# A change to a kernel

A Trainium2 kernel in raw Bass. Each change is traced through the code before it is run; then its result is given, and at the end why.

## The inputs

The reference program's inputs, by name, type and shape:

~~~text
x: float32 [2, 1024, 256]
ctx_512: float32 [2, 77, 128]
g_xattn: float32 [2]
g_ffn: float32 [2]
L0_xattn_Wq: float32 [256, 256]
L0_xattn_bq: float32 [256]
L0_xattn_Wk: float32 [128, 256]
L0_xattn_bk: float32 [256]
L0_xattn_Wv: float32 [128, 256]
L0_xattn_bv: float32 [256]
L0_ffn_w1: float32 [256, 1024]
L0_ffn_b1: float32 [1024]
L0_ffn_w2: float32 [1024, 256]
L0_ffn_b2: float32 [256]
L1_xattn_Wq: float32 [256, 256]
L1_xattn_bq: float32 [256]
L1_xattn_Wk: float32 [128, 256]
L1_xattn_bk: float32 [256]
L1_xattn_Wv: float32 [128, 256]
L1_xattn_bv: float32 [256]
L1_xattn_Wo: float32 [256, 256]
L1_xattn_bo: float32 [256]
L1_ffn_wg: float32 [256, 8]
L1_ffn_w1: float32 [8, 256, 1024]
L1_ffn_b1: float32 [8, 1024]
L1_ffn_w2: float32 [8, 1024, 256]
L1_ffn_b2: float32 [8, 256]
~~~

## The kernel

This version passes the check below. Parts that the changes do not touch are left out, as marked.

~~~python
from contextlib import ExitStack
import concourse.bass as bass
from concourse import mybir
F32 = mybir.dt.float32
F32R = mybir.dt.float32r
BF16 = mybir.dt.bfloat16
I32 = mybir.dt.int32
U32 = mybir.dt.uint32
ALU = mybir.AluOpType
ACT = mybir.ActivationFunctionType
AX_X = mybir.AxisListType.X
P = 128
GRID8 = 1.5 * 2.0 ** 15
GRID2 = 1.5 * 2.0 ** 21
GRID0 = 1.5 * 2.0 ** 23
STEP = 0.25
# ... lines 17 to 22 stand in the diff
def flamingo_gated_two_layers(nc, x, ctx_512, g_xattn, g_ffn,
                              Wq0, bq0, Wk0, bk0, Wv0, bv0, w1_0, b1_0, w2_0, b2_0,
                              Wq1, bq1, Wk1, bk1, Wv1, bv1, Wo1, bo1, wg, w1, b1, w2, b2, out):
    B, S, D = x.shape
    KEYS, CD = ctx_512.shape[1:]
    FF = w1_0.shape[1]
    NE = wg.shape[1]
    TOK = B * S
    NT = TOK // P
    NC = NT // 4
    KD = D // P
    PAIRS = FF // (2 * P)
    HEADS, HD = 16, D // 16
    HH = HEADS // KD
    HK = HH * KEYS
    KJ = -(-HK // P)
    CAP = 2 * TOK // NE
    SLOT_TILES = NE * CAP // P
    KP = KEYS + 1
    NB_PAIRS = NC * PAIRS
# ... lines 43 to 47 left out
    normed_rows = nc.dram_tensor("normed_rows", [TOK, D], F32).ap()
    normed_tiles = normed_rows.rearrange("(t p) d -> p t d", p=P)
    with ExitStack() as ctx:
        def sb(name, shape, dt=F32):
            return ctx.enter_context(nc.sbuf_tensor(name, shape, dt))
        def sem(name):
            return ctx.enter_context(nc.semaphore(name))
        xr = sb("residual", [P, NT, D])
# ... lines 56 to 58 left out
        xn = sb("xn", [P, 2, 4, D])
# ... lines 60 to 63 left out
        tmp = sb("tmp", [P, 8192])
        kv = sb("kv", [P, 2 * 2 * HK])
        Vblk = sb("Vblk", [P, KJ, 4, P + HH])
# ... lines 67 to 70 left out
        wg_hi = sb("wg_hi", [P, KD, NE], F32R)
        wg_lo = sb("wg_lo", [P, KD, NE], F32R)
# ... lines 73 to 76 left out
        ident = sb("ident", [P, P])
# ... lines 78 to 81 left out
        tg = sb("tg", [P, 4])
        minus_half = sb("minus_half", [P, 4])
        st = sb("st", [P, 2, 4, 6])
# ... lines 85 to 87 left out
        slot_gate = sb("slot_gate", [P, SLOT_TILES])
        src_idx = sb("src_idx", [P, SLOT_TILES], I32)
        dst_idx = sb("dst_idx", [P, SLOT_TILES], I32)
        small = sb("small", [P, 64])
        PS = ctx.enter_context(nc.psum_tensor("PS", [P, 8, 512], F32))
        B1_0, B1, BK0, BQ0, BQ1, BK1 = 0, 8, 8 + 8 * NE, 10 + 8 * NE, 12 + 8 * NE, 14 + 8 * NE
        def view(a, *shape):
            n = 1
            for s in shape:
                n *= s
            v = tmp[:, a:a + n]
            names = " ".join(f"d{i}" for i in range(len(shape)))
            if len(shape) == 1:
                return v
            return v.rearrange(f"p ({names}) -> p {names}", **{f"d{i}": s for i, s in enumerate(shape)})
# ... lines 103 to 136 left out
        aB = view(0, 2, 2, 512)
        kB = view(2048, 2, 2, 512)
# ... lines 139 to 181 stand in the diff
        tD = view(4096, 4, D)
        T = PS[:, 0:2, :]
        H = PS[:, 2:6, :].rearrange("p (s f) n -> p s f n", s=2)
        O = PS[:, 6:8, :].rearrange("p b (t d) -> p (b t) d", d=D)
        SA = PS[:, 2, 0:4 * KP].rearrange("p (t n) -> p t n", t=4)
# ... lines 187 to 192 stand in the diff
        x_loaded = [sem(f"x_loaded{c}") for c in range(NC)]
        setup_loaded = sem("setup_loaded")
# ... lines 195 to 207 left out
        xn_ready = sem("xn_ready")
        xn_saved = [sem(f"xn_saved{s}") for s in range(2)]
        tr_ready = sem("tr_ready")
        xhi_ready = sem("xhi_ready")
        xlo_ready = sem("xlo_ready")
# ... lines 213 to 227 left out
        hT_used = sem("hT_used")
# ... lines 229 to 233 left out
        q_copied = sem("q_copied")
        c_scores = sem("c_scores")
        c_shift = sem("c_shift")
        c_exp = sem("c_exp")
# ... lines 238 to 240 left out
        c_copB = sem("c_copB")
        c_pv = sem("c_pv")
        c_conc = sem("c_conc")
        c_ctr = sem("c_ctr")
        c_ctcopied = sem("c_ctcopied")
        c_wo = sem("c_wo")
# ... lines 247 to 253 stand in the diff
        rt_hot = sem("rt_hot")
        rt_slots = sem("rt_slots")
# ... lines 256 to 265 stand in the diff
            elif stage == 1:
                eng.wait_ge(x1_ready, 4 * (c + 1))
            elif stage == 2:
                eng.wait_ge(x2_ready, c + 1)
# ... lines 270 to 276 stand in the diff
                eng.wait_ge(hid_ready, PAIRS * (c + 1))
# ... lines 278 to 284 stand in the diff
        N_SETUP = 18
        @block.sync
        def _(sp):
            def load(dst, src):
                sp.dma_start(dst, src).then_inc(setup_loaded, 16)
            sp.dma_start(xr[:, 0:4, :], xf[:, 0:4, :]).then_inc(x_loaded[0], 16)
# ... lines 291 to 308 left out
            sp.dma_start(wo[:, :, :], Wo1.rearrange("(k p) e -> p k e", p=P)).then_inc(late_loaded, 16)
            sp.dma_start(b2_bc[:, :], b2_0.partition_broadcast(P)).then_inc(late_loaded, 16)
            sp.dma_start(bo_bc[:, :], bo1.partition_broadcast(P)).then_inc(late_loaded, 16)
            def load_unit(u):
                p = u % PAIRS
                a, b = (w1_0, w2_0) if u < PAIRS else (w1[u // PAIRS - 1], w2[u // PAIRS - 1])
                if u >= 2:
                    sp.wait_ge(w_hi_ready, u - 1)
                    sp.wait_ge(w_lo_ready, u - 1)
                dst = w_raw[:, u % 2, :, :, :]
                sp.dma_start(dst[:, 0, :, :],
                             a.rearrange("(k p) f -> p k f", p=P)[:, :, 256 * p:256 * p + 256]
                             ).then_inc(raw_loaded[u % 2], 16)
# ... lines 322 to 338 stand in the diff
        def _(pool):
            def link(ins, n=[0]):
                n[0] += 1
                ins.then_inc(pool_chain, 1)
                pool.wait_ge(pool_chain, n[0])
            pool.memset(minus_half[:, :], -0.5).then_inc(consts_made, 1)
            link(pool.memset(ident[:, :], 0.0))
            pool.affine_select(out=ident[:, :], in_=ident[:, :], compare_op=ALU.not_equal, fill=1.0,
                               base=0, pattern=[[-1, P]], channel_multiplier=1).then_inc(consts_made, 1)
            pool.memset(ones_row[:, :], 1.0).then_inc(consts_made, 1)
            link(pool.memset(headmask, 1.0))
            link(pool.affine_select(out=headmask, in_=headmask, compare_op=ALU.is_ge, fill=0.0,
                                    base=0, pattern=[[-HD, HH]], channel_multiplier=1))
            pool.affine_select(out=headmask, in_=headmask, compare_op=ALU.is_ge, fill=0.0,
                               base=HD - 1, pattern=[[HD, HH]], channel_multiplier=-1).then_inc(consts_made, 1)
            link(pool.memset(rowmask, 1.0))
            link(pool.affine_select(out=rowmask, in_=rowmask, compare_op=ALU.is_ge, fill=0.0,
                                    base=0, pattern=[[P, KJ], [-KEYS, HH]], channel_multiplier=1))
            pool.affine_select(out=rowmask, in_=rowmask, compare_op=ALU.is_ge, fill=0.0,
                               base=KEYS - 1, pattern=[[-P, KJ], [KEYS, HH]],
                               channel_multiplier=-1).then_inc(consts_made, 1)
            pool.memset(ones_bf[:, :], 1.0).then_inc(consts_made, 1)
            link(pool.memset(tri[:, :], 1.0))
            pool.affine_select(out=tri[:, :], in_=tri[:, :], compare_op=ALU.is_ge, fill=0.0,
                               base=-1, pattern=[[1, P]], channel_multiplier=-1).then_inc(consts_made, 1)
            pool.wait_ge(consts_made, 7)
            def power(r):
                pool.wait_ge(var_ready, r + 1)
                pool.tensor_tensor(rstd[:, r % 2, :], ve[:, r % 2, :], minus_half[:, :],
                                   ALU.pow).then_inc(rstd_ready, 1)
            def low_parts(u):
                pool.wait_ge(w_hi_ready, u + 1)
                pool.tensor_tensor(w_lo[:, u % RING, :, :, :].rearrange("p a b c -> p (a b c)"),
                                   w_raw[:, u % 2, :, :, :].rearrange("p a b c -> p (a b c)"),
                                   w_hi[:, u % RING, :, :, :].rearrange("p a b c -> p (a b c)").bitcast(F32),
                                   ALU.subtract).then_inc(w_lo_ready, 1)
# ... lines 375 to 378 left out
            for g in range(NB_PAIRS + 1):
                if g < NB_PAIRS:
                    pool.wait_ge(gelu_ready, 2 * (g + 1))
                    pool.tensor_tensor(g1B[:, g % 2, :, :], g0B[:, g % 2, :, :], g1B[:, g % 2, :, :],
                                       ALU.subtract).then_inc(slope_ready, 1)
                    if g % PAIRS == 1:
                        power(NC + g // PAIRS + 1)
                if g >= 1:
                    k = g - 1
                    pool.wait_ge(hhi_ready, k + 1)
                    if k >= 4:
# ... lines 390 to 414 stand in the diff
                    pool.indirect_dma_start(xn[:, e % 2, j, :], None, normed_rows,
                                            bass.IndirectOffsetOnAxis(ap=src_idx[:, a:a + 1].bitcast(U32), axis=0),
                                            bounds_check=TOK - 1, oob_is_err=False).then_inc(gathered[e % 2], 16)
# ... lines 418 to 437 left out
        def _(act):
            def link(ins, n=[0]):
                n[0] += 1
                ins.then_inc(act_chain, 1)
                act.wait_ge(act_chain, n[0])
            def x_hi(r):
                act.wait_ge(tr_ready, r + 1)
                if r >= 2:
                    round_used(act, r - 2)
                act.activation(xT_hi[:, r % 2, :, :], T, ACT.Copy).then_inc(xhi_ready, 1)
            def high_parts(u):
                act.wait_ge(raw_loaded[u % 2], 32 * (u // 2 + 1))
                if u >= RING:
                    v = u - RING
                    last = NB_PAIRS if v < PAIRS else NB_PAIRS + v - PAIRS + 1
                    act.wait_ge(hT_used, last)
                if u == RING - 1:
                    act.wait_ge(a_scores, NC)
                act.activation(w_hi[:, u % RING, :, :, :].rearrange("p a b c -> p (a b c)"),
                               w_raw[:, u % 2, :, :, :].rearrange("p a b c -> p (a b c)"),
                               ACT.Copy).then_inc(w_hi_ready, 1)
# ... lines 459 to 470 left out
            for g in range(NB_PAIRS + 1):
# ... lines 472 to 481 left out
                if g >= 1:
                    k = g - 1
                    act.wait_ge(quant_ready, k + 1)
                    if k >= 4:
                        act.wait_ge(hT_used, k - 3)
                    act.activation(hT_hi[:, k % 4, :, :], kB[:, k % 2, :, :], ACT.Copy).then_inc(hhi_ready, 1)
            for t in range(NT + 2):
                if t < NT and t % 4 == 0:
                    act.wait_ge(q_ready, t // 4 + 1)
                    for m in range(KD):
                        act.activation(qT[:, m, :], T[:, m, :], ACT.Identity,
                                       bias=biasT[:, BQ1 + m:BQ1 + m + 1]).then_inc(q_copied, 1)
# ... lines 494 to 525 stand in the diff
            for G in range(NE * PAIRS):
                e, p = divmod(G, PAIRS)
                act.wait_ge(hid_ready, NB_PAIRS + G + 1)
                if G >= 2:
                    act.wait_ge(hlo_ready, NB_PAIRS + G - 1)
# ... lines 531 to 540 left out
        def _(dve):
            def link(ins, n=[0]):
                n[0] += 1
# ... lines 544 to 554 stand in the diff
                link(ins)
                dve.tensor_scalar(ve[:, r % 2, :], mv[:, r % 2, :, 1], LN_EPS, None, ALU.add).then_inc(var_ready, 1)
            def apply(r):
# ... lines 558 to 567 stand in the diff
            def x_lo(r):
                dve.wait_ge(xhi_ready, r + 1)
                dve.tensor_tensor(xT_lo[:, r % 2, :, :], T, xT_hi[:, r % 2, :, :].bitcast(F32),
                                  ALU.subtract).then_inc(xlo_ready, 1)
# ... lines 572 to 696 left out
            def shift(t):
# ... lines 698 to 711 left out
            def normalise(s):
                dve.wait_ge(c_pv, s + 1)
                pv = PV.rearrange("p (m n) -> p m n", m=2)
                rc = recC[:, s % 2, :].rearrange("p (m h) -> p m h", m=2)
                if s >= 2:
                    dve.wait_ge(c_ctr, s - 1)
                link(dve.reciprocal(rc, pv[:, :, P:P + HH]))
                dve.tensor_tensor(conc[:, s % 2, :].rearrange("p (m h d) -> p m h d", m=2, h=HH),
                                  pv[:, :, 0:P].rearrange("p m (h d) -> p m h d", h=HH),
                                  bcast(rc.unsqueeze(3), [P, 2, HH, HD]), ALU.mult).then_inc(c_conc, 1)
            def heads_residual(s):
                dve.wait_ge(c_wo, s + 1)
                y = yC[:, s % 2, :]
                dve.tensor_tensor(y, AT1[:, 256:512], bo_bc[:, :], ALU.add).then_inc(c_wofree, 1)
# ... lines 726 to 789 stand in the diff
                                        notfirst.rearrange("p e s -> p (e s)"), tile_count, 0.0,
                                        ALU.mult, ALU.add))
            link(dve.tensor_tensor(posall.rearrange("p e k t -> p (e k t)"),
                                   incl.rearrange("p e k t -> p (e k t)"), tile_count, ALU.subtract))
# ... lines 794 to 799 left out
            link(dve.scalar_tensor_tensor(out=bl, in0=al, scalar=-float(P), in1=posk, op0=ALU.mult, op1=ALU.add))
            ixf2 = ixf.rearrange("p k t -> p (k t)")
            link(dve.scalar_tensor_tensor(out=al, in0=ixf2, scalar=float(CAP // P), in1=al,
# ... lines 803 to 830 stand in the diff
                dve.wait_ge(hT_used, k - 3)
                dve.tensor_copy(hT_hi[:, k % 4, :, :], gD[:, G % 2, :, :]).then_inc(hhi_ready, 1)
                dve.wait_ge(hhi_ready, k + 1)
                dve.tensor_tensor(hT_lo[:, k % 4, :, :], gD[:, G % 2, :, :],
                                  hT_hi[:, k % 4, :, :].bitcast(F32), ALU.subtract).then_inc(hlo_ready, 1)
            def low_parts(u):
                dve.wait_ge(w_hi_ready, u + 1)
                dve.tensor_tensor(w_lo[:, u % RING, :, :, :].rearrange("p a b c -> p (a b c)"),
                                  w_raw[:, u % 2, :, :, :].rearrange("p a b c -> p (a b c)"),
# ... lines 840 to 845 stand in the diff
                dve.wait_ge(o_free, NC + e + 1)
                if e >= 2:
# ... lines 848 to 864 left out
        def _(pe):
            def split_mm(o, lhs, rhs, start, stop, skip=False):
                (lh, ll), (rh, rl) = lhs, rhs
                pe.matmul(o, lh, rh, start=start, stop=False, skip_group_check=skip)
                pe.matmul(o, lh, rl, start=False, stop=False, skip_group_check=skip)
                return pe.matmul(o, ll, rh, start=False, stop=stop, skip_group_check=skip)
            def transpose_x(r):
                if r < 4 * NC:
                    pe.wait_ge(xn_ready, r + 1)
# ... lines 874 to 889 stand in the diff
            for b in range(2):
                pe.transpose(PS[:, 2, KEYS * b:KEYS * (b + 1)], ctx_sb[0:KEYS, b, :], ident[0:KEYS, 0:KEYS])
            pe.transpose(PS[:, 2, 256:256 + NBR], bias_rows[0:NBR, :], ident[0:NBR, 0:NBR])
# ... lines 893 to 952 left out
            def hidden(g):
                r = NC + g // PAIRS if g < NB_PAIRS else 4 * NC + (g - NB_PAIRS) // PAIRS
                u = unit_of(g)
                pe.wait_ge(xlo_ready, r + 1)
                pe.wait_ge(w_lo_ready, u + 1)
                if 2 <= g < NB_PAIRS:
# ... lines 959 to 964 stand in the diff
                    for k in range(KD):
                        w = [a[:, u % RING, 0, k, P * f:P * f + P] for a in (w_hi, w_lo)]
                        ins = split_mm(H[:, g % 2, f, :], w, xT(r, k), k == 0, k == KD - 1)
                ins.then_inc(hid_ready, 1)
            def project(g):
# ... lines 970 to 974 left out
                elif p == 0:
                    pe.wait_ge(x1_ready, NT)
# ... lines 977 to 983 left out
                ins.then_inc(hT_used, 1)
            for g in range(NB_PAIRS + LAG):
# ... lines 986 to 989 left out
                if g >= LAG:
# ... lines 991 to 1007 stand in the diff
                        pe.wait_ge(o_free, NC)
                    else:
                        pe.wait_ge(c_shift, t)
                    for m, a, z, bank, col in score_pieces():
# ... lines 1012 to 1019 stand in the diff
                    e = eC[:, s % 2, :, :].rearrange("p h k -> p (h k)")
                    def turn(jj, dst):
                        m, j = divmod(jj, KJ)
                        n = min(P, HK - j * P)
                        return pe.transpose(dst[0:n, :], e[:, m * HK + j * P:m * HK + j * P + n], ident[:, :])
                    pe.wait_ge(c_exp, s + 1)
# ... lines 1026 to 1039 left out
                    if s >= 1:
                        pe.wait_ge(c_conc, s)
                    pv = PV.rearrange("p (m n) -> p m n", m=2)
                    for q, jj in enumerate(ORDER):
                        if q == 4:
# ... lines 1045 to 1089 stand in the diff
            for G in range(NE * PAIRS + LAG):
                if G < NE * PAIRS:
                    hidden(NB_PAIRS + G)
# ... lines 1093 to 1116 left out
~~~

## The check

Each version is built for the chip and then run in the instruction-level simulator with its race detector on. The run must end, and the outputs must be finite and agree with the reference within bounds. A version can fail by a data race, a semaphore race, a deadlock, NaN or inf, wrong values, a read of memory that it has not written, or a refusal by the build. The simulator fills memory that was never written with NaN and refuses most reads of bytes that still belong to an earlier tile.

## Change 1, to the kernel above

~~~diff
--- before.py
+++ after.py
@@ -17,6 +17,8 @@
 LN_EPS = 1e-5
 GATE_EPS = 1e-9
 ORDER = [0, 1, 2, 3, 5, 6, 7, 8, 4, 9]
+ROUNDS = ([(0, c) for c in range(4)] + [(1, c) for c in range(4)]
+          + [(2, 0), (2, 1), (2, 2), (3, 0), (2, 3), (3, 1), (3, 2), (3, 3)])
 LAG = 3
 def bcast(ap, shape):
     return ap.to_broadcast(shape)
@@ -139,43 +141,52 @@
         g0B = view(4096, 2, 2, 512)
         g1B = view(6144, 2, 2, 512)
         eC = view(0, 2, HEADS, KEYS)
-        eT = view(2464, 2, 2 * KJ, P)
+        eT = view(2464, 2 * KJ, P)
         qT = view(5024, KD, 512)
         conc = view(6048, 2, D)
         concT = view(6560, 2, KD, P)
         yC = view(7072, 2, D)
         nmaxC = view(7584, 2, HEADS)
         recC = view(7616, 2, HEADS)
+        lgT = view(7648, 512)
         Kblk = kv[:, :].rearrange("p (a b n) -> p a b n", a=2, b=2)
-        onehotB = view(0, 32, P)
-        onehotA = view(4096, 32, 32)
-        sel = view(5120, 32, 2, 32)
-        r_at = [7168]
-        def small_take(n):
-            v = tmp[:, r_at[0]:r_at[0] + n]
+        r_at = [3744]
+        def small_take(*shape):
+            n = 1
+            for d in shape:
+                n *= d
+            v = view(r_at[0], *shape)
             r_at[0] += n
-            assert r_at[0] <= 8192
             return v
-        logits = small_take(NT * NE).rearrange("p (t e) -> p t e", t=NT)
-        top = small_take(NT * NE).rearrange("p (t e) -> p t e", t=NT)
-        topi = small_take(NT * NE).rearrange("p (t e) -> p t e", t=NT)
-        gval = small_take(32).rearrange("p (k t) -> p k t", k=2)
-        ixf = small_take(32).rearrange("p (k t) -> p k t", k=2)
+        logits = small_take(NT, NE)
+        top = small_take(NT, NE)
+        topi = small_take(NT, NE)
+        elog = small_take(NT, NE)
+        gval = small_take(2, NT)
+        ixf = small_take(2, NT)
+        scr_idx = small_take(2, 32)
+        notfirst = small_take(NE, 2 * NT)
         posk = small_take(32)
         al = small_take(32)
-        bl = small_take(32)
-        scr_idx = small_take(64).rearrange("p (a n) -> p a n", a=2)
+        bl = small_take(16).bitcast(BF16)
         iota_e = small_take(NE)
         iota_a = small_take(32)
-        iota_b = small_take(P)
-        idp1 = small_take(NT)
+        iota_b = small_take(P // 2).bitcast(BF16)
+        part1 = small_take(1)
+        tile_no = small_take(NT)
         sume = small_take(NT)
-        maskf = view(0, NE, 2, NT)
-        incl = view(256, NE, 2, NT)
-        notfirst = view(512, NE, 2 * NT)
-        posall = view(768, NE, 2, NT)
-        elog = view(1024, NT, NE)
-        mask_bf = ctx.enter_context(nc.sbuf_tensor("mask_bf", [P, NE, 2, NT], BF16))
+        mask_bf = small_take(NE * NT).bitcast(BF16).rearrange("p (e k t) -> p e k t", e=NE, k=2)
+        assert r_at[0] <= 5024
+        r_at[0] = 0
+        maskf = small_take(NE, 2, NT)
+        incl = small_take(NE, 2, NT)
+        posall = small_take(NE, 2, NT)
+        gleft = small_take(2, NT)
+        gate_bf = small_take(3 * NT).bitcast(BF16).rearrange("p (a k t) -> p a k t", a=3, k=2)
+        onehotB = view(5120, 2048).bitcast(BF16).rearrange("p (q n) -> p q n", q=32)
+        sel_tok = view(7168, 1024).bitcast(BF16).rearrange("p (q a n) -> p q a n", q=32, a=2)
+        sel_gate = view(2048, 1536).bitcast(BF16).rearrange("p (q a n) -> p q a n", q=32, a=3)
+        onehotA = view(1024, 32, 32)
         b2e_bc = kv[:, 0:NE * D].rearrange("p (e d) -> p e d", e=NE)
         gD = view(0, 2, 2, 512)
         yD = view(2048, 2, 4, D)
@@ -187,6 +198,7 @@
         ATA = PS[:, 3, :]
         SC = PS[:, 2:5, :]
         AT0, AT1, PV = PS[:, 5, :], PS[:, 6, :], PS[:, 7, 0:2 * (P + HH)]
+        LG = PS[:, 1, 0:4 * NE].rearrange("p (t e) -> p t e", t=4)
         def score_pieces():
             return [(0, 0, 6 * KEYS, 0, 0), (0, 6 * KEYS, HK, 1, 0),
                     (1, 0, 4 * KEYS, 1, 2 * KEYS), (1, 4 * KEYS, HK, 2, 0)]
@@ -247,7 +259,10 @@
         c_wofree = sem("c_wofree")
         x3_ready = sem("x3_ready")
         out_init = sem("out_init")
+        lgT_ready = sem("lgT_ready")
+        lgT_copied = sem("lgT_copied")
         lg_ready = sem("lg_ready")
+        lg_copied = sem("lg_copied")
         rt_in = sem("rt_in")
         rt_exp = sem("rt_exp")
         rt_rank = sem("rt_rank")
@@ -256,10 +271,15 @@
         idx_ready = sem("idx_ready")
         b2e_loaded = sem("b2e_loaded")
         rt_consts = sem("rt_consts")
+        gates_read = sem("gates_read")
         gathered = [sem(f"gathered{s}") for s in range(2)]
         e_gelu = sem("e_gelu")
         y_ready = sem("y_ready")
         added = sem("added")
+        def round_of(stage, c):
+            return ROUNDS.index((stage, c))
+        def saves_before(r):
+            return sum(1 for q in range(r % 2, r, 2) if ROUNDS[q][0] == 3)
         def x_ready(eng, stage, c):
             if stage == 0:
                 eng.wait_ge(x_loaded[c], 16)
@@ -270,7 +290,7 @@
             else:
                 eng.wait_ge(x3_ready, 4 * (c + 1))
         def round_used(eng, r):
-            s, c = divmod(r, NC)
+            s, c = ROUNDS[r] if r < 4 * NC else (4, 0)
             if s == 0:
                 eng.wait_ge(a_scores, c + 1)
             elif s == 1:
@@ -278,7 +298,7 @@
             elif s == 2:
                 eng.wait_ge(q_ready, c + 1)
             elif s == 3:
-                eng.wait_ge(lg_ready, c + 1)
+                eng.wait_ge(lgT_ready, c + 1)
             else:
                 eng.wait_ge(hid_ready, NB_PAIRS + PAIRS * (r - 4 * NC + 1))
         block = ctx.enter_context(nc.Block())
@@ -322,17 +342,24 @@
                 sp.dma_start(dst[:, 1, :, :],
                              b[256 * p:256 * p + 256, :].rearrange("(f p) d -> p f d", p=P)
                              ).then_inc(raw_loaded[u % 2], 16)
-            for u in range(3 * PAIRS):
-                load_unit(u)
-            for c in range(NC):
+            def save(c):
                 sp.wait_ge(x3_ready, 4 * (c + 1))
                 sp.dma_start(out_tiles[:, 4 * c:4 * c + 4, :], xr[:, 4 * c:4 * c + 4, :]).then_inc(out_init, 16)
-                sp.wait_ge(xn_ready, 3 * NC + c + 1)
-                sp.dma_start(normed_tiles[:, 4 * c:4 * c + 4, :], xn[:, c % 2, :, :]).then_inc(xn_saved[c % 2], 16)
-                if c == NC - 1:
-                    sp.wait_ge(c_scores, NT)
-                    sp.dma_start(b2e_bc, b2.rearrange("e d -> (e d)").partition_broadcast(P)
-                                 .rearrange("p (e d) -> p e d", e=NE)).then_inc(b2e_loaded, 16)
+                r = round_of(3, c)
+                sp.wait_ge(xn_ready, r + 1)
+                sp.dma_start(normed_tiles[:, 4 * c:4 * c + 4, :], xn[:, r % 2, :, :]).then_inc(xn_saved[r % 2], 16)
+            for u in range(2 * PAIRS + 1):
+                load_unit(u)
+            save(0)
+            load_unit(2 * PAIRS + 1)
+            load_unit(2 * PAIRS + 2)
+            save(1)
+            load_unit(2 * PAIRS + 3)
+            save(2)
+            sp.wait_ge(c_scores, NT)
+            sp.dma_start(b2e_bc, b2.rearrange("e d -> (e d)").partition_broadcast(P)
+                         .rearrange("p (e d) -> p e d", e=NE)).then_inc(b2e_loaded, 16)
+            save(3)
             for u in range(3 * PAIRS, (NE + 1) * PAIRS):
                 load_unit(u)
         @block.gpsimd
@@ -390,25 +417,28 @@
                         pool.wait_ge(hT_used, k - 3)
                     pool.tensor_tensor(hT_lo[:, k % 4, :, :], kB[:, k % 2, :, :],
                                        hT_hi[:, k % 4, :, :].bitcast(F32), ALU.subtract).then_inc(hlo_ready, 1)
-            for c in range(NC):
-                low_parts(PAIRS + 2 * c)
-                power(2 * NC + c + 1)
-                low_parts(PAIRS + 2 * c + 1)
-            pool.wait_ge(x3_ready, 4 * NC)
+            pool.wait_ge(hT_used, NB_PAIRS)
             flag = dict(allow_small_or_imprecise_dtypes=True)
             pool.iota(iota_e, pattern=[[1, NE]], base=0, channel_multiplier=0, **flag).then_inc(rt_consts, 1)
             pool.iota(iota_a, pattern=[[1, 32]], base=0, channel_multiplier=0, **flag).then_inc(rt_consts, 1)
             pool.iota(iota_b, pattern=[[1, P]], base=0, channel_multiplier=0, **flag).then_inc(rt_consts, 1)
-            pool.iota(idp1, pattern=[[P, NT]], base=1, channel_multiplier=1, **flag).then_inc(rt_consts, 1)
+            pool.iota(part1, pattern=[[1, 1]], base=1, channel_multiplier=1, **flag).then_inc(rt_consts, 1)
+            pool.iota(tile_no, pattern=[[1, NT]], base=0, channel_multiplier=0, **flag).then_inc(rt_consts, 1)
             link(pool.memset(notfirst, 1.0))
             pool.memset(notfirst[:, :, 0:1], 0.0).then_inc(rt_consts, 1)
-            for c in range(1, NC):
-                power(3 * NC + c)
+            for c in range(NC):
+                if c + 1 < NC:
+                    power(round_of(2, c + 1))
+                low_parts(PAIRS + 2 * c)
+                if c >= 1:
+                    power(round_of(3, c - 1))
+                low_parts(PAIRS + 2 * c + 1)
+            power(round_of(3, NC - 1))
             def gather(e):
                 if e == 0:
                     pool.wait_ge(idx_ready, 1)
-                    for saved in xn_saved:
-                        pool.wait_ge(saved, 16 * (NC // 2))
+                    for q, saved in enumerate(xn_saved):
+                        pool.wait_ge(saved, 16 * saves_before(4 * NC + q))
                 pool.wait_ge(tr_ready, 4 * NC + e - 1)
                 for j in range(4):
                     a = 4 * e + j
@@ -494,32 +524,33 @@
                 if 1 <= t <= NT:
                     s = t - 1
                     act.wait_ge(c_trA, 2 * s + 1)
-                    if s >= 2:
-                        act.wait_ge(c_pv, s - 1)
-                    act.activation(eT[:, s % 2, 0:4, :], AT0.rearrange("p (j n) -> p j n", j=4),
+                    if s >= 1:
+                        act.wait_ge(c_pv, s)
+                    act.activation(eT[:, 0:4, :], AT0.rearrange("p (j n) -> p j n", j=4),
                                    ACT.Copy).then_inc(c_copA, 1)
                     act.wait_ge(c_trB, s + 1)
-                    act.activation(eT[:, s % 2, 4:8, :], AT1.rearrange("p (j n) -> p j n", j=4),
+                    act.activation(eT[:, 4:8, :], AT1.rearrange("p (j n) -> p j n", j=4),
                                    ACT.Copy).then_inc(c_copB, 1)
                     act.wait_ge(c_trA, 2 * s + 2)
                     n = HK - (KJ - 1) * P
-                    act.activation(eT[0:n, s % 2, 8:10, :], AT0[0:n, 0:2 * P].rearrange("p (j n) -> p j n", j=2),
+                    act.activation(eT[0:n, 8:10, :], AT0[0:n, 0:2 * P].rearrange("p (j n) -> p j n", j=2),
                                    ACT.Copy).then_inc(c_copA, 1)
-                if t < NT:
-                    act.wait_ge(c_shift, t + 1)
-                    act.activation(eC[:, t % 2, :, :], eC[:, t % 2, :, :], ACT.Exp, scale=HD ** -0.5
-                                   ).then_inc(c_exp, 1)
-                    if t % 4 == 2:
-                        x_hi(2 * NC + t // 4 + 1)
-                    if t % 2 == 1:
-                        high_parts(PAIRS + t // 2)
                 if t >= 2:
                     s = t - 2
                     act.wait_ge(c_ctr, s + 1)
                     act.activation(concT[:, s % 2, :, :], AT1[:, 0:256].rearrange("p (k n) -> p k n", k=2),
                                    ACT.Copy).then_inc(c_ctcopied, 1)
-            for c in range(1, NC):
-                x_hi(3 * NC + c)
+                if t < NT and t % 4 == 2 and t // 4 + 1 < NC:
+                    x_hi(round_of(2, t // 4 + 1))
+                if t < NT and t % 4 == 3 and t // 4 >= 1:
+                    x_hi(round_of(3, t // 4 - 1))
+                if t < NT:
+                    act.wait_ge(c_shift, t + 1)
+                    act.activation(eC[:, t % 2, :, :], eC[:, t % 2, :, :], ACT.Exp, scale=HD ** -0.5
+                                   ).then_inc(c_exp, 1)
+                    if t % 2 == 1:
+                        high_parts(PAIRS + t // 2)
+            x_hi(round_of(3, NC - 1))
             act.wait_ge(rt_in, 1)
             act.activation(elog, elog, ACT.Exp).then_inc(rt_exp, 1)
             x_hi(4 * NC)
@@ -544,11 +575,12 @@
                 ins.then_inc(dve_chain, 1)
                 dve.wait_ge(dve_chain, n[0])
             def stats(r):
-                x_ready(dve, r // NC, r % NC)
+                stage, c = ROUNDS[r]
+                x_ready(dve, stage, c)
                 if r >= 2:
                     dve.wait_ge(rstd_ready, r - 1)
                 for i in range(4):
-                    ins = dve.bn_stats(st[:, r % 2, i, :], xr[:, 4 * (r % NC) + i, :])
+                    ins = dve.bn_stats(st[:, r % 2, i, :], xr[:, 4 * c + i, :])
                 link(ins)
                 for i in range(4):
                     ins = dve.bn_aggr(mv[:, r % 2, i, :], st[:, r % 2, i, :])
@@ -558,10 +590,10 @@
                 dve.wait_ge(rstd_ready, r + 1)
                 if r >= 2:
                     dve.wait_ge(tr_ready, r - 1)
-                if r >= 3 * NC + 2:
-                    dve.wait_ge(xn_saved[r % 2], 16 * ((r - 3 * NC) // 2))
+                if saves_before(r):
+                    dve.wait_ge(xn_saved[r % 2], 16 * saves_before(r))
                 for i in range(4):
-                    ins = dve.tensor_scalar(xn[:, r % 2, i, :], xr[:, 4 * (r % NC) + i, :],
+                    ins = dve.tensor_scalar(xn[:, r % 2, i, :], xr[:, 4 * ROUNDS[r][1] + i, :],
                                             mv[:, r % 2, i, 0:1], rstd[:, r % 2, i:i + 1],
                                             ALU.subtract, ALU.mult)
                 ins.then_inc(xn_ready, 1)
@@ -726,64 +758,65 @@
                 dve.wait_ge(c_wofree, s + 1)
                 dve.scalar_tensor_tensor(out=xr[:, s, :], in0=y, scalar=tg[:, 1:2], in1=xr[:, s, :],
                                          op0=ALU.mult, op1=ALU.add).then_inc(x3_ready, 1)
-            for t in range(NT + 2):
-                if t < NT:
-                    r = 2 * NC + t // 4 + 1
-                    shift(t)
-                    if t % 4 == 0:
-                        stats(r)
-                    if t % 4 == 1:
-                        apply(r)
-                if 1 <= t <= NT:
-                    normalise(t - 1)
-                if t >= 2:
-                    heads_residual(t - 2)
-                if t < NT and t % 4 == 2:
-                    x_lo(r)
+            def copy_logits(c):
+                dve.wait_ge(lgT_ready, c + 1)
+                if c >= 1:
+                    dve.wait_ge(lg_ready, c)
+                dve.tensor_copy(lgT[0:NE, :], T[0:NE, 0, :]).then_inc(lgT_copied, 1)
+            def take_logits(c):
+                dve.wait_ge(lg_ready, c + 1)
+                dve.tensor_copy(logits[:, 4 * c:4 * c + 4, :], LG).then_inc(lg_copied, 1)
             def top_two(c):
-                dve.wait_ge(lg_ready, c + 1)
-                link(dve.tensor_copy(logits[:, 4 * c:4 * c + 4, :], PS[:, 7 - c, 0:32]
-                                     .rearrange("p (t e) -> p t e", t=4)))
+                here = slice(4 * c, 4 * c + 4)
+                dve.wait_ge(lg_copied, c + 1)
                 for t in range(4 * c, 4 * c + 4):
                     ins = dve.max(top[:, t, :], logits[:, t, :])
                 link(ins)
                 for t in range(4 * c, 4 * c + 4):
                     ins = dve.max_index(topi[:, t, :].bitcast(U32), top[:, t, :], logits[:, t, :])
                 link(ins)
-            for c in range(NC):
-                if c + 1 < NC:
-                    stats(3 * NC + c + 1)
-                    apply(3 * NC + c + 1)
-                top_two(c)
-                if c + 1 < NC:
-                    x_lo(3 * NC + c + 1)
-            dve.wait_ge(rt_consts, 5)
-            m1 = top[:, :, 0:1]
-            dve.tensor_tensor(elog, logits, bcast(m1, [P, NT, NE]), ALU.subtract).then_inc(rt_in, 1)
-            dve.wait_ge(rt_in, 1)
-            for k in range(2):
-                ins = dve.tensor_copy(ixf[:, k, :], topi[:, :, k].bitcast(U32))
-            link(ins)
-            for k in range(2):
-                ins = dve.tensor_tensor(mask_bf[:, :, k, :].rearrange("p e t -> p t e"),
-                                        bcast(ixf[:, k, :].unsqueeze(2), [P, NT, NE]),
-                                        bcast(iota_e.unsqueeze(1), [P, NT, NE]), ALU.is_equal)
-            ins.then_inc(rt_rank, 1)
-            dve.wait_ge(rt_rank, 1)
-            dve.wait_ge(rt_exp, 1)
-            link(dve.tensor_reduce(sume, elog, AX_X, ALU.add))
-            link(dve.reciprocal(sume, sume))
-            link(dve.tensor_tensor(elog, elog, bcast(sume.unsqueeze(2), [P, NT, NE]), ALU.mult))
-            for k in range(2):
-                m = mask_bf[:, :, k, :].rearrange("p e t -> p t e")
-                link(dve.tensor_tensor(maskf.rearrange("p e k t -> p k t e")[:, k, :, :], elog, m, ALU.mult))
-                link(dve.tensor_reduce(gval[:, k, :], maskf.rearrange("p e k t -> p k t e")[:, k, :, :],
-                                       AX_X, ALU.add))
-            link(dve.tensor_tensor(sume, gval[:, 0, :], gval[:, 1, :], ALU.add))
-            link(dve.tensor_scalar(sume, sume, GATE_EPS, None, ALU.max))
-            link(dve.reciprocal(sume, sume))
-            link(dve.tensor_tensor(gval, gval, bcast(sume.unsqueeze(1), [P, 2, NT]), ALU.mult))
-            link(dve.tensor_scalar(gval, gval, tg[:, 3:4], None, ALU.mult))
+                link(dve.tensor_copy(ixf[:, :, here], topi[:, here, 0:2].bitcast(U32).rearrange("p t k -> p k t")))
+                if c == 0:
+                    dve.wait_ge(rt_consts, 6)
+                for k in range(2):
+                    ins = dve.tensor_tensor(mask_bf[:, :, k, here].rearrange("p e t -> p t e"),
+                                            bcast(ixf[:, k, here].unsqueeze(2), [P, 4, NE]),
+                                            bcast(iota_e.unsqueeze(1), [P, 4, NE]), ALU.is_equal)
+                return ins
+            for t in range(NT + 2):
+                c = t // 4
+                if t < NT:
+                    shift(t)
+                    if t % 4 == 1 and c + 1 < NC:
+                        apply(round_of(2, c + 1))
+                    if t % 4 == 2 and c + 1 < NC:
+                        x_lo(round_of(2, c + 1))
+                    if t % 4 == 3 and c >= 1:
+                        x_lo(round_of(3, c - 1))
+                if t % 4 == 0 and c >= 2:
+                    copy_logits(c - 2)
+                if 1 <= t <= NT:
+                    normalise(t - 1)
+                if t % 4 == 1 and c >= 2:
+                    take_logits(c - 2)
+                if t >= 2:
+                    heads_residual(t - 2)
+                if t % 4 == 1 and c >= 1:
+                    stats(round_of(3, c - 1))
+                    if c >= 2:
+                        link(top_two(c - 2))
+                if t < NT:
+                    if t % 4 == 0 and c + 1 < NC:
+                        stats(round_of(2, c + 1))
+                    if t % 4 == 2 and c >= 1:
+                        apply(round_of(3, c - 1))
+            r = round_of(3, NC - 1)
+            apply(r)
+            x_lo(r)
+            copy_logits(NC - 1)
+            take_logits(NC - 1)
+            top_two(NC - 1).then_inc(rt_rank, 1)
+            dve.tensor_tensor(elog, logits, bcast(top[:, :, 0:1], [P, NT, NE]), ALU.subtract).then_inc(rt_in, 1)
             dve.wait_ge(rt_rank, 2)
             tile_count = PS[:, 5, 256:512]
             link(dve.tensor_tensor_scan(incl.rearrange("p e k t -> p (e k t)"),
@@ -803,28 +836,56 @@
                                           op0=ALU.mult, op1=ALU.add))
             link(dve.tensor_scalar(posk, posk, float(CAP), 1000.0, ALU.is_ge, ALU.mult))
             link(dve.tensor_tensor(al, al, posk, ALU.add))
+            dve.tensor_tensor(onehotB[:, 0:8, :], bcast(bl[:, 0:8].unsqueeze(2), [P, 8, P]),
+                              bcast(iota_b.unsqueeze(1), [P, 8, P]), ALU.is_equal).then_inc(rt_hot, 1)
             link(dve.tensor_tensor(onehotA, bcast(al.unsqueeze(2), [P, 32, 32]),
                                    bcast(iota_a.unsqueeze(1), [P, 32, 32]), ALU.is_equal))
+            dve.tensor_scalar(sel_tok[:, :, 0, :], onehotA, part1, None, ALU.mult)
             for k in range(2):
-                dve.tensor_tensor(sel[:, 16 * k:16 * k + 16, 0, :], onehotA[:, 16 * k:16 * k + 16, :],
-                                  bcast(idp1.unsqueeze(2), [P, NT, 32]), ALU.mult)
-                ins = dve.tensor_tensor(sel[:, 16 * k:16 * k + 16, 1, :], onehotA[:, 16 * k:16 * k + 16, :],
-                                        bcast(gval[:, k, :].unsqueeze(2), [P, NT, 32]), ALU.mult)
-            link(ins)
-            for q in range(4):
+                ins = dve.tensor_tensor(sel_tok[:, 16 * k:16 * k + 16, 1, :], onehotA[:, 16 * k:16 * k + 16, :],
+                                        bcast(tile_no.unsqueeze(2), [P, NT, 32]), ALU.mult)
+            ins.then_inc(rt_hot, 1)
+            for q in range(1, 4):
                 dve.tensor_tensor(onehotB[:, 8 * q:8 * q + 8, :],
                                   bcast(bl[:, 8 * q:8 * q + 8].unsqueeze(2), [P, 8, P]),
                                   bcast(iota_b.unsqueeze(1), [P, 8, P]), ALU.is_equal).then_inc(rt_hot, 1)
+            dve.wait_ge(rt_exp, 1)
+            link(dve.tensor_reduce(sume, elog, AX_X, ALU.add))
+            link(dve.reciprocal(sume, sume))
+            link(dve.tensor_tensor(elog, elog, bcast(sume.unsqueeze(2), [P, NT, NE]), ALU.mult))
             dve.wait_ge(rt_slots, 1)
-            tok1 = PS[:, 4, 0:32]
-            dve.tensor_copy(slot_gate[:, :], PS[:, 4, 32:64])
-            link(dve.tensor_scalar(scr_idx[:, 0, :], tok1, 1.0, -1.0, ALU.max, ALU.add))
-            link(dve.tensor_scalar(scr_idx[:, 1, :], tok1, 0.0, 2.0 * TOK, ALU.is_equal, ALU.mult))
-            dve.tensor_copy(src_idx[:, :], scr_idx[:, 0, :])
+            link(dve.tensor_copy(posk, PS[:, 4, 0:32]))
+            link(dve.scalar_tensor_tensor(out=posk, in0=PS[:, 4, 32:64], scalar=float(P), in1=posk,
+                                          op0=ALU.mult, op1=ALU.add))
+            link(dve.tensor_scalar(scr_idx[:, 0, :], posk, 1.0, -1.0, ALU.max, ALU.add))
+            dve.tensor_copy(src_idx[:, :], scr_idx[:, 0, :]).then_inc(idx_ready, 1)
+            link(dve.tensor_scalar(scr_idx[:, 1, :], posk, 0.0, 2.0 * TOK, ALU.is_equal, ALU.mult))
             dve.tensor_tensor(dst_idx[:, :], scr_idx[:, 0, :], scr_idx[:, 1, :], ALU.add).then_inc(idx_ready, 1)
-            dve.wait_ge(idx_ready, 1)
+            for k in range(2):
+                m = mask_bf[:, :, k, :].rearrange("p e t -> p t e")
+                link(dve.tensor_tensor(maskf.rearrange("p e k t -> p k t e")[:, k, :, :], elog, m, ALU.mult))
+                link(dve.tensor_reduce(gval[:, k, :], maskf.rearrange("p e k t -> p k t e")[:, k, :, :],
+                                       AX_X, ALU.add))
+            link(dve.tensor_tensor(sume, gval[:, 0, :], gval[:, 1, :], ALU.add))
+            link(dve.tensor_scalar(sume, sume, GATE_EPS, None, ALU.max))
+            link(dve.reciprocal(sume, sume))
+            link(dve.tensor_tensor(gval, gval, bcast(sume.unsqueeze(1), [P, 2, NT]), ALU.mult))
+            link(dve.tensor_scalar(gval, gval, tg[:, 3:4], None, ALU.mult))
+            link(dve.tensor_copy(gate_bf[:, 0, :, :], gval))
+            link(dve.tensor_tensor(gleft, gval, gate_bf[:, 0, :, :], ALU.subtract))
+            link(dve.tensor_copy(gate_bf[:, 1, :, :], gleft))
+            link(dve.tensor_tensor(gleft, gleft, gate_bf[:, 1, :, :], ALU.subtract))
+            link(dve.tensor_copy(gate_bf[:, 2, :, :], gleft))
+            for a in range(3):
+                ins = dve.tensor_tensor(sel_gate[:, :, a, :], onehotA,
+                                        bcast(gate_bf[:, a, :, :].rearrange("p k t -> p (k t)").unsqueeze(2),
+                                              [P, 32, 32]), ALU.mult)
+            ins.then_inc(rt_hot, 1)
+            dve.wait_ge(rt_slots, 2)
+            link(dve.tensor_copy(slot_gate[:, :], PS[:, 5, 64:96]))
+            link(dve.tensor_tensor(slot_gate[:, :], slot_gate[:, :], PS[:, 5, 32:64], ALU.add))
+            dve.tensor_tensor(slot_gate[:, :], slot_gate[:, :], PS[:, 5, 0:32], ALU.add).then_inc(gates_read, 1)
             x_lo(4 * NC)
-            dve.wait_ge(b2e_loaded, 16)
             def split_hidden(G):
                 k = NB_PAIRS + G
                 dve.wait_ge(e_gelu, 2 * (G + 1))
@@ -840,6 +901,8 @@
                                   w_hi[:, u % RING, :, :, :].rearrange("p a b c -> p (a b c)").bitcast(F32),
                                   ALU.subtract).then_inc(w_lo_ready, 1)
             def expert_out(e):
+                if e == 0:
+                    dve.wait_ge(b2e_loaded, 16)
                 dve.wait_ge(hT_used, NB_PAIRS + PAIRS * (e + 1))
                 dve.tensor_tensor(tD, O, bcast(b2e_bc[:, e, :].unsqueeze(1), [P, 4, D]),
                                   ALU.add).then_inc(o_free, 1)
@@ -874,16 +937,23 @@
                 else:
                     e = r - 4 * NC
                     pe.wait_ge(gathered[e % 2], 64 * (e // 2 + 1))
-                if r >= 1:
-                    pe.wait_ge(xlo_ready, r)
-                if r > 2 * NC and r < 4 * NC:
-                    pe.wait_ge(q_copied, KD * min(NC, r - 2 * NC))
+                T_free(r)
                 for i in range(4):
                     for k in range(KD):
                         ins = pe.transpose(T[:, k, P * i:P * i + P], xn[:, r % 2, i, P * k:P * k + P], ident[:, :])
                 ins.then_inc(tr_ready, 1)
             def xT(r, k, a=0, n=512):
                 return xT_hi[:, r % 2, k, a:a + n], xT_lo[:, r % 2, k, a:a + n]
+            queries, logit_chunks, logit_rows = [0], [0], [0]
+            def T_free(r):
+                if r >= 1:
+                    pe.wait_ge(xlo_ready, r)
+                if queries[0]:
+                    pe.wait_ge(q_copied, KD * queries[0])
+                if logit_chunks[0]:
+                    pe.wait_ge(lgT_copied, logit_chunks[0])
+                if logit_rows[0]:
+                    pe.wait_ge(lg_copied, logit_rows[0])
             pe.wait_ge(consts_made, 3)
             transpose_x(0)
             pe.wait_ge(setup_loaded, 16 * N_SETUP)
@@ -959,6 +1029,8 @@
                     pe.wait_ge(pre_ready, 2 * (g - 1))
                 elif g == 0:
                     pe.wait_ge(val_copied, KJ)
+                elif g == NB_PAIRS + 1:
+                    pe.wait_ge(gates_read, 1)
                 elif g >= NB_PAIRS + 2:
                     pe.wait_ge(e_gelu, 2 * (g - NB_PAIRS - 1))
                 for f in range(2):
@@ -991,17 +1063,43 @@
                     project(g - LAG)
             pe.wait_ge(setup_sbuf, 9)
             pe.wait_ge(late_loaded, 48)
+            def logits_columns(c):
+                r = round_of(3, c)
+                pe.wait_ge(xlo_ready, r + 1)
+                T_free(0)
+                for k in range(KD):
+                    ins = split_mm(T[0:NE, 0, :], (wg_hi[:, k, :], wg_lo[:, k, :]), xT(r, k), k == 0, k == KD - 1)
+                ins.then_inc(lgT_ready, 1)
+                logit_chunks[0] += 1
+            def logits_rows(c):
+                pe.wait_ge(lgT_copied, c + 1)
+                for i in range(4):
+                    ins = pe.transpose(LG[:, i, :], lgT[0:NE, P * i:P * i + P], ident[0:NE, 0:NE])
+                ins.then_inc(lg_ready, 1)
+                logit_rows[0] += 1
+            def turn_heads(s):
+                pe.wait_ge(c_conc, s + 1)
+                pe.wait_ge(c_copB, min(s + 2, NT))
+                if s >= 1:
+                    pe.wait_ge(c_wofree, s)
+                for k in range(KD):
+                    ins = pe.transpose(AT1[:, P * k:P * k + P], conc[:, s % 2, P * k:P * k + P], ident[:, :])
+                ins.then_inc(c_ctr, 1)
             for t in range(NT + 2):
+                c = t // 4
                 if t < NT:
-                    c = t // 4
                     b = c // (NC // 2)
                     if t % 4 == 0:
-                        pe.wait_ge(xlo_ready, 2 * NC + c + 1)
+                        pe.wait_ge(xlo_ready, round_of(2, c) + 1)
+                        if c >= 2:
+                            pe.wait_ge(xlo_ready, round_of(3, c - 2) + 1)
+                        T_free(0)
                         for m in range(KD):
                             for k in range(KD):
                                 w = [a[:, k, P * m:P * m + P] for a in (wq_hi, wq_lo)]
-                                ins = split_mm(T[:, m, :], w, xT(2 * NC + c, k), k == 0, k == KD - 1)
+                                ins = split_mm(T[:, m, :], w, xT(round_of(2, c), k), k == 0, k == KD - 1)
                         ins.then_inc(q_ready, 1)
+                        queries[0] += 1
                     pe.wait_ge(q_copied, KD * (c + 1))
                     if t == 0:
                         pe.wait_ge(pre_ready, 2 * NB_PAIRS)
@@ -1012,8 +1110,14 @@
                         ins = pe.matmul(SC[:, bank, col:col + z - a], qT[:, m, P * (t % 4):P * (t % 4) + P],
                                         Kblk[:, m, b, a:z], start=True, stop=True)
                     ins.then_inc(c_scores, 1)
-                    if t % 4 == 2:
-                        transpose_x(2 * NC + c + 1)
+                    if t % 4 == 2 and c + 1 < NC:
+                        transpose_x(round_of(2, c + 1))
+                    if t % 4 == 3 and c >= 1:
+                        transpose_x(round_of(3, c - 1))
+                if t % 4 == 0 and c >= 2:
+                    logits_columns(c - 2)
+                if t % 4 == 1 and c >= 2:
+                    logits_rows(c - 2)
                 if 1 <= t <= NT:
                     s = t - 1
                     b = s // (NT // 2)
@@ -1045,45 +1149,38 @@
                             pe.wait_ge(c_copB, s + 1)
                         if q == 8:
                             pe.wait_ge(c_copA, 2 * s + 2)
+                            if t >= 2:
+                                turn_heads(t - 2)
                         m, j = divmod(jj, KJ)
                         n = min(P, HK - j * P)
-                        ins = pe.matmul(pv[:, m, :], eT[0:n, s % 2, q, :], Vblk[0:n, j, 2 * b + m, :],
+                        ins = pe.matmul(pv[:, m, :], eT[0:n, q, :], Vblk[0:n, j, 2 * b + m, :],
                                         start=(q == 0), stop=(q == 2 * KJ - 1), skip_group_check=True)
                     ins.then_inc(c_pv, 1)
+                if t > NT:
+                    turn_heads(t - 2)
                 if t >= 2:
                     s = t - 2
-                    pe.wait_ge(c_conc, s + 1)
-                    pe.wait_ge(c_copB, min(s + 2, NT))
-                    if s >= 1:
-                        pe.wait_ge(c_wofree, s)
-                    for k in range(KD):
-                        ins = pe.transpose(AT1[:, P * k:P * k + P], conc[:, s % 2, P * k:P * k + P], ident[:, :])
-                    ins.then_inc(c_ctr, 1)
                     pe.wait_ge(c_ctcopied, s + 1)
                     for k in range(KD):
                         ins = pe.matmul(AT1[:, 256:512], concT[:, s % 2, k, :], wo[:, k, :],
                                         start=(k == 0), stop=(k == KD - 1))
                     ins.then_inc(c_wo, 1)
-            for c in range(NC):
-                if c + 1 < NC:
-                    transpose_x(3 * NC + c + 1)
-                pe.wait_ge(xlo_ready, 3 * NC + c + 1)
-                if c == 0:
-                    pe.wait_ge(c_conc, NT)
-                for i in range(4):
-                    o = PS[:, 7 - c, NE * i:NE * i + NE]
-                    for k in range(KD):
-                        ins = split_mm(o, xT(3 * NC + c, k, P * i, P), (wg_hi[:, k, :], wg_lo[:, k, :]),
-                                       k == 0, k == KD - 1)
-                ins.then_inc(lg_ready, 1)
+            transpose_x(round_of(3, NC - 1))
+            logits_columns(NC - 1)
+            logits_rows(NC - 1)
             pe.wait_ge(rt_rank, 1)
             pe.wait_ge(consts_made, 7)
             marks = mask_bf[:, :, :, :].rearrange("p e k t -> p (e k t)")
             pe.matmul(PS[:, 5, 0:256], tri[:, :], marks, start=True, stop=True)
             pe.matmul(PS[:, 5, 256:512], ones_bf[:, :], marks, start=True, stop=True).then_inc(rt_rank, 1)
             for q in range(32):
-                pe.wait_ge(rt_hot, q // 8 + 1)
-                ins = pe.matmul(PS[:, 4, 0:64], onehotB[:, q, :], sel[:, q, :, :].rearrange("p a n -> p (a n)"),
+                pe.wait_ge(rt_hot, q // 8 + 2)
+                ins = pe.matmul(PS[:, 4, 0:64], onehotB[:, q, :], sel_tok[:, q, :, :].rearrange("p a n -> p (a n)"),
+                                start=(q == 0), stop=(q == 31))
+            ins.then_inc(rt_slots, 1)
+            pe.wait_ge(rt_hot, 6)
+            for q in range(32):
+                ins = pe.matmul(PS[:, 5, 0:96], onehotB[:, q, :], sel_gate[:, q, :, :].rearrange("p a n -> p (a n)"),
                                 start=(q == 0), stop=(q == 31))
             ins.then_inc(rt_slots, 1)
             transpose_x(4 * NC)
~~~

### Trace

1. Hunks in order.
   - `ROUNDS` renumbers the sixteen normalise rounds: (2,0..2)=8..10, (3,0)=11, (2,3)=12, (3,1..3)=13..15.
   - The views change: `eT` has a single slot, `lgT` is new, and much of the routing scratch moves to 3744 and up, with a bf16 `onehotB`.
   - `LG` is in bank 1. New semaphores: `lgT_ready`, `lgT_copied`, `lg_copied`, `gates_read`.
   - `round_used` and the `xn_saved` counts use `ROUNDS`. SP interleaves `save(c)` with the loads. Pool reorders its constants and powers.
   - ACT moves concT and `x_hi` ahead of Exp.
   - DVE folds router logits into the heads loop, and tokens and gates are routed separately.
   - PE gains `T_free`, `logits_columns`, `logits_rows`, `turn_heads`, and a second slot matmul in bank 5.

2. Sizes. `eC` ends at 2464 = 32·KEYS, so KEYS=77, HK=616, KJ=5; NE=8, NT=16, NC=4. The 2·PAIRS units of the heads loop number 8, so PAIRS=4 and NB_PAIRS=16. `eT` is 10·128=1280 and ends at 3744. The takes are 512+32+32+64+256+32+32+16+8+32+64+1+16+16+128=1241, ending at 4985, under 5024. The low takes end at 848, below `onehotA` at 1024..2048. `sel_gate` is 2048..3584, `onehotB` 5120..7168, `sel_tok` 7168..8192. `lgT` is 7648..8160, just after `recC`. The bf16 counts are 4096, 2048, 3072, 256 and 96, matching each rearrange.

3. Do early constants land on live bytes? Pool waits `hT_used, NB_PAIRS` in place of `x3_ready`. `kB` ends at 4096 and `g0B` at 6144, so the constants sit on both. project(15) consumed hT 15, which required every quantise, gelu and slope read before it. The FFN residual lines are left out, but the four stage-B views fill all 8192 columns, which leaves no scratch there. `rt_consts` gets six increments and DVE waits 6. Values up to 128 are exact in bf16.

4. DVE round order. Stats: 9 at t=0, 10 at 4, 11 at 5, 12 at 8, 13 at 9, 14 at 13, 15 at 17. Apply: 9 at 1, 10 at 5, 11 at 6, 12 at 9, 13 at 10, 14 at 14, 15 after the loop. x_lo: 9 at 2, 10 at 6, 11 at 7, 12 at 10, 13 at 11, 14 at 15, then 15. All ascend. Stats(11) needs `x3_ready` 4, given by heads_residual(3) earlier at t=5; stats(15) follows residual(15) at t=17. `mv` and `rstd` slots: stats(13) comes after apply(11), and stats(12) after apply(10).

5. Pool order: power 9, units 4,5; power 10, unit 6, power 11, unit 7; power 12, unit 8, power 13, unit 9; unit 10, power 14, unit 11; power 15. Could apply(11) at t=6 wait for ever? Power 11 needs `w_hi_ready` 7, given at ACT t=5. Power 13 needs unit 8 (ACT t=9) for apply at t=10. Power 14 needs unit 10 (t=13) for t=14. All run forward.

6. SP. save(0) sits after load 8 and needs `xn_ready` 12 from t=6. ACT t=11 needs load 9, issued after save(0). Load 10 needs hi/lo 9, from t=9. save(1) needs `xn_ready` 14 from t=10. Load 11 follows, for ACT t=15. apply(13) waits `xn_saved[1]` 16, and `saves_before(13)` is 1 (round 11). apply(15) waits 32, from save(1); apply(14) needs none. The gather waits 16 on slot 0 (round 14) and 48 on slot 1 (11, 13, 15). One save at a time is in flight per slot semaphore, since each later apply waits for the earlier save, so the DMA increments cannot mix. No cycle.

7. Is bank 0/1 ever overwritten early? At t=8 PE waits `xlo_ready` 12, covering transpose 11 at t=7, and `q_copied` 4. It writes q, then waits `q_copied` 6. `logits_columns(0)` writes T[0:8,0,:] from xT slot 1. DVE copies it at t=8; `logits_rows(0)` at t=9 waits `lgT_copied` 1, then writes bank 1. Transpose 12 at t=10 goes through `T_free`: xlo 12, q 6, lgT 1, lg 1. At t=12 the wait is xlo 14, covering round 13. At the tail, transpose 15 waits lgT 3 and lg 3. Thus no engine reads a bank that PE writes. Rewriting `lgT` waits `lg_ready, c`, so the PE reads are over.

8. xT slots. x_hi(12) needs round 10 used: `q_ready` 3, at t=8. x_hi(13) needs (3,0): `lgT_ready` 1. x_hi(14) needs `q_ready` 4. x_hi(15) needs `lgT_ready` 2, x_hi(16) 3, x_hi(17) 4. Each counts a matmul that PE issues earlier.

9. Single `eT`. ACT waits `c_pv, s` before the first copy of s, which covers all of the previous reads. The last piece is written and read on 104 partitions. PE pv(s) waits copA, copB and copA again.

10. `turn_heads(t-2)` inside the pv group at q=8. Bank 6 is not the pv bank, 7. It waits `c_conc`, given at DVE t-1, `c_copB` t (this turn's copy done) and `c_wofree` t-2. ACT at t does its copies, then `c_ctr`, then `x_hi`, then Exp. PE transposed round 9 before the heads part of t=2, so nothing is circular. At t=17 the `t > NT` branch runs it once. The waits of the e transposes on AT1 are left out, but their place relative to the turn is as before.

11. Routing tail. The last mask op increments `rt_rank` to 1 and PE takes it to 2. `rt_hot`: first onehotB 1, sel_tok 2, the others 3..5, gates 6. PE waits q//8+2 = 2..5, then 6. The unlinked `sel_tok` plane 0 precedes the counted op in DVE's strict FIFO queue. Token+1 is 128·tile + part1, which matches `idp1`; empty slots stay 0. The gate is three bf16 parts with one nonzero per sum, added as 64:96, 32:64, 0:32. `elog` now survives the ranking. Do the left-out lines before `bl` use it as an fp32 temporary? They are not shown; the printed write gives 0..127, exact.

12. Bank 5 reuse. The gate matmul waits `rt_hot` 6, after the DVE rank reads. hidden(17) writes banks 4,5 behind `gates_read`; hidden(16) writes 2,3 and needs xlo 17, later in DVE order. `gD` slot 0 is therefore written after the routing scratch is dead. `idx_ready` 1 frees only the gather of `src_idx`; the scatter lines are left out, and its data comes from `expert_out`, later on DVE than `dst_idx`. `b2e_bc` is written after `c_scores` 16 and read behind `b2e_loaded`.

13. Legality. The fp32 transpose from 8 partitions uses `ident[0:NE, 0:NE]`. Each DVE op has at most one PSUM input, the gate sum included, and no reduce writes bf16. The Trainium skill does not say whether iota may write bf16; the code passes the small-dtype flag.

14. Weighing. No fault was found. The riskiest new access is the logits traffic through T's banks, closed by `pe.wait_ge(lg_copied, logit_rows[0])` and its neighbours in `T_free`. What remains is left-out code around `bl`, AT1 and the scatter. The forecast is a pass.

Verdict before the run: it passes the check (chance of passing: 82 in 100).

### Result

The version passed the check.

## Why change 1 passed

A near version failed with a data race:

~~~text
PsumBankConflict: PSUM bank conflict (core 0): DVE READ(PS) and the earlier PE WRITE(PS) both use PSUM bank 6, partitions 0-31, and nothing orders them: the earlier instruction is PE instruction #1393 and engine DVE is only synchronized with PE instructions through #1387.
Prior Instruction I-4452 :  PE Matmult out=[dt.float32@PS_set+3200:[[4096, 128], [1, 128]]] in=[dt.float32@ident_set:[[128, 128], [1, 128]], dt.float32@tmp_set+6432:[[8192, 128], [1, 128]]] start_tensor_calc=True stop_tensor_calc=True is_transpose=True tile_size=(128, 128) tile_position=(0, 0)  update:S[c_ctr]++1
[cut]
~~~

From that version to this one:

~~~diff
--- before.py
+++ after.py
@@ -1081,4 +1081,6 @@
                 pe.wait_ge(c_conc, s + 1)
                 pe.wait_ge(c_copB, min(s + 2, NT))
+                if s >= 1:
+                    pe.wait_ge(c_wofree, s)
                 for k in range(KD):
                     ins = pe.transpose(AT1[:, P * k:P * k + P], conc[:, s % 2, P * k:P * k + P], ident[:, :])
~~~

The easiest place to break is bank 6, `AT1`. There PE transposes `conc` into columns 0 to 255 and puts the output projection in 256:512, which DVE reads in `heads_residual`. The change moves the transposes into `turn_heads`, which mid-loop runs inside the pv group, before the rest of that turn. What orders them behind the previous read is `if s >= 1: pe.wait_ge(c_wofree, s)`: the add that reads `AT1[:, 256:512]` for turn s-1 gives the s-th `c_wofree`.

The near version lacks exactly that wait. Its message names a PE transpose in bank 6 that updates `c_ctr`, and a DVE read. Output offset 3200 is 6·512+128 and input offset 6432 is 6048+256+128, so it is the k=1 transpose of slot 1, an odd s. Likely it is s=15 in the `t > NT` branch. There `c_copB` 16 is already met, and `c_conc` 16 comes from `normalise(15)`, which DVE issues before `heads_residual(14)`. No e transposes stand in front. Mid-loop turns also depend on the waits before the e transposes, which are left out.

The columns are disjoint, but the bank is shared. The rule is in the message and in the Trainium skill's PSUM page: accesses by two engines to one bank and quadrant must be ordered.

The trace in hindsight. The forecast was right. Step 10 decided it: it lists "`c_wofree` t-2" among the waits of `turn_heads` and notes the single run at t=17. It only lists that wait, though, and never says which DVE read it holds back; step 14 names `T_free` as the riskiest access instead. One detail of step 3 is false: the Pool constants do not sit on both views. `notfirst` starts at 4384 and `tile_no` ends at 4841, so they lie inside `g0B` alone; of the scratch taken from 3744 up, only 3744 to 4096 (`logits`, `top` and the start of `topi`), which DVE writes, lies on `kB`. The slip does not change the step's conclusion, since the wait on `hT_used` covers both views. Steps 3, 10, 11 and 12 leaned on left-out lines: the FFN residual, the waits of the e transposes, the lines around `bl`, and the scatter. The pass settles those doubts for the simulated run only, as it does step 13's question about iota writing bf16; on the chip they are not run.

To carry over. When PE writes are moved earlier into a bank that DVE reads at other columns, find the wait that orders them behind that read (here the one on the read's own semaphore, `c_wofree`), and test the last trip, where neighbouring work that might have given the order is gone.
